# Retuned projection order, take lags and Pool placement in the pipelined two-layer Mamba stack

A Trainium2 kernel in raw Bass, reviewed for correctness before it was run.

## The reference

~~~python
import numpy as np
import jax
import jax.numpy as jnp
def _softmax(x, axis=-1):
    return jax.nn.softmax(x, axis=axis)
def _gelu(x):
    return jax.nn.gelu(x, approximate=True)
def _silu(x):
    return jax.nn.silu(x)
def _sigmoid(x):
    return jax.nn.sigmoid(x)
def _layernorm(x, axis=-1, eps=1e-05):
    m = jnp.mean(x, axis=axis, keepdims=True)
    v = jnp.var(x, axis=axis, keepdims=True)
    return (x - m) / jnp.sqrt(v + eps)
def _scatter_add(tgt, idx, src, axis=0):
    return tgt.at[idx].add(src)
def _segment_sum(src, seg, n):
    return jax.ops.segment_sum(src, seg, n)
kernel_name = 'mk_sandwich_d1_jaxref_r2_cdaef4'
def setup_inputs(seed: int=0):
    np.random.seed(seed)
    _w = jnp.asarray
    def _L0_attn_setup():
        import jax, jax.numpy as jnp
        import numpy as np
        N_LAYERS = 2
        D_MODEL = 512
        EXPAND = 2
        D_INNER = EXPAND * D_MODEL
        D_STATE = 16
        D_CONV = 4
        DT_RANK = (D_MODEL + 15) // 16
        BATCH = 2
        SEQ = 512
        def _mamba_block(x, W_in, w_c, b_c, W_x, W_dt, b_dt, A_log, Dp, W_out):
            xz = jnp.einsum('bld,ed->ble', x, W_in)
            xc, z = jnp.split(xz, 2, axis=-1)
            xc = xc.transpose(0, 2, 1)
            xc = jax.lax.conv_general_dilated(xc, w_c, window_strides=(1,), padding=[(D_CONV - 1, 0)], dimension_numbers=('NCH', 'OIH', 'NCH'), feature_group_count=D_INNER) + b_c[None, :, None]
            u = jax.nn.silu(xc).transpose(0, 2, 1)
            x_dbl = jnp.einsum('bld,ed->ble', u, W_x)
            dt, Bm, Cm = jnp.split(x_dbl, [DT_RANK, DT_RANK + D_STATE], axis=-1)
            delta = jax.nn.softplus(jnp.einsum('blr,dr->bld', dt, W_dt) + b_dt)
            A = -jnp.exp(A_log)
            dA = jnp.exp(jnp.einsum('bld,dn->bldn', delta, A))
            dBu = jnp.einsum('bld,bln,bld->bldn', delta, Bm, u)
            def step(h, inp):
                dA_t, dBu_t, C_t = inp
                h = dA_t * h + dBu_t
                return (h, jnp.einsum('bdn,bn->bd', h, C_t))
            h0 = jnp.zeros((x.shape[0], D_INNER, D_STATE), x.dtype)
            _, ys = jax.lax.scan(step, h0, (dA.transpose(1, 0, 2, 3), dBu.transpose(1, 0, 2, 3), Cm.transpose(1, 0, 2)))
            y = ys.transpose(1, 0, 2) + u * Dp
            y = y * jax.nn.silu(z)
            return jnp.einsum('bld,od->blo', y, W_out)
        def _forward(x, in_proj_w, conv_w, conv_b, x_proj_w, dt_proj_w, dt_proj_b, A_log, D, out_proj_w):
            residual = x
            for i in range(N_LAYERS):
                x = _mamba_block(x, in_proj_w[i], conv_w[i], conv_b[i], x_proj_w[i], dt_proj_w[i], dt_proj_b[i], A_log[i], D[i], out_proj_w[i])
            return x + residual
        key = jax.random.key(seed)
        ks = jax.random.split(key, 8)
        x = jax.random.normal(ks[0], (BATCH, SEQ, D_MODEL), jnp.float32)
        in_proj_w = jax.random.normal(ks[1], (N_LAYERS, 2 * D_INNER, D_MODEL), jnp.float32) * 0.02
        conv_w = jax.random.normal(ks[2], (N_LAYERS, D_INNER, 1, D_CONV), jnp.float32) * 0.2
        conv_b = jnp.zeros((N_LAYERS, D_INNER), jnp.float32)
        x_proj_w = jax.random.normal(ks[3], (N_LAYERS, DT_RANK + 2 * D_STATE, D_INNER), jnp.float32) * 0.02
        dt_proj_w = jax.random.normal(ks[4], (N_LAYERS, D_INNER, DT_RANK), jnp.float32) * 0.1
        dt_proj_b = jnp.full((N_LAYERS, D_INNER), float(np.log(np.expm1(0.01))), jnp.float32)
        A_log = jnp.tile(jnp.log(jnp.arange(1, D_STATE + 1, dtype=jnp.float32))[None, None, :], (N_LAYERS, D_INNER, 1))
        D = jnp.ones((N_LAYERS, D_INNER), jnp.float32)
        out_proj_w = jax.random.normal(ks[5], (N_LAYERS, D_MODEL, D_INNER), jnp.float32) * 0.02
        return {'x': x, 'in_proj_w': in_proj_w, 'conv_w': conv_w, 'conv_b': conv_b, 'x_proj_w': x_proj_w, 'dt_proj_w': dt_proj_w, 'dt_proj_b': dt_proj_b, 'A_log': A_log, 'D': D, 'out_proj_w': out_proj_w}
    _L0_attn_in = _L0_attn_setup()
    def _L0_ffn_setup():
        import jax, jax.numpy as jnp
        import numpy as np
        LN_EPS = 1e-05
        NORM_EPS = 1e-12
        def _layernorm(x, gamma, beta):
            mu = x.mean(axis=-1, keepdims=True)
            var = ((x - mu) ** 2).mean(axis=-1, keepdims=True)
            return (x - mu) * jax.lax.rsqrt(var + LN_EPS) * gamma + beta
        def _l2norm(x, axis):
            n = jnp.sqrt((x ** 2).sum(axis=axis, keepdims=True))
            return x / jnp.maximum(n, NORM_EPS)
        key = jax.random.key(seed)
        ks = jax.random.split(key, 4)
        B, N, D, E, S, H = (64, 128, 512, 16, 16, 128)
        x = jax.random.normal(ks[0], (B, N, D), dtype=jnp.float32)
        mu = jax.random.normal(ks[1], (D, E, S), dtype=jnp.float32) / np.sqrt(D)
        w1 = jax.random.normal(ks[2], (E, D, H), dtype=jnp.float32) * np.sqrt(2.0 / D)
        w2 = jax.random.normal(ks[3], (E, H, D), dtype=jnp.float32) * np.sqrt(2.0 / (H + D))
        return {'x': x, 'ln_gamma': jnp.ones((D,), jnp.float32), 'ln_beta': jnp.zeros((D,), jnp.float32), 'mu': mu, 'scale': jnp.ones((1,), jnp.float32), 'w1': w1, 'b1': jnp.zeros((E, H), jnp.float32), 'w2': w2, 'b2': jnp.zeros((E, D), jnp.float32)}
    _L0_ffn_in = _L0_ffn_setup()
    _d = {'L0_attn_x': _L0_attn_in['x'], 'L0_attn_in_proj_w': _L0_attn_in['in_proj_w'], 'L0_attn_conv_w': _L0_attn_in['conv_w'], 'L0_attn_conv_b': _L0_attn_in['conv_b'], 'L0_attn_x_proj_w': _L0_attn_in['x_proj_w'], 'L0_attn_dt_proj_w': _L0_attn_in['dt_proj_w'], 'L0_attn_dt_proj_b': _L0_attn_in['dt_proj_b'], 'L0_attn_A_log': _L0_attn_in['A_log'], 'L0_attn_D': _L0_attn_in['D'], 'L0_attn_out_proj_w': _L0_attn_in['out_proj_w'], 'L0_ffn_ln_gamma': _L0_ffn_in['ln_gamma'], 'L0_ffn_ln_beta': _L0_ffn_in['ln_beta'], 'L0_ffn_mu': _L0_ffn_in['mu'], 'L0_ffn_scale': _L0_ffn_in['scale'], 'L0_ffn_w1': _L0_ffn_in['w1'], 'L0_ffn_b1': _L0_ffn_in['b1'], 'L0_ffn_w2': _L0_ffn_in['w2'], 'L0_ffn_b2': _L0_ffn_in['b2']}
    _x0 = _d['L0_attn_x']
    _d['L0_attn_x'] = jax.random.normal(jax.random.fold_in(jax.random.key(seed), 1), (1, 8192, 512), dtype=_x0.dtype)
    del _x0
    return _d
def reference(L0_attn_x, L0_attn_in_proj_w, L0_attn_conv_w, L0_attn_conv_b, L0_attn_x_proj_w, L0_attn_dt_proj_w, L0_attn_dt_proj_b, L0_attn_A_log, L0_attn_D, L0_attn_out_proj_w, L0_ffn_ln_gamma, L0_ffn_ln_beta, L0_ffn_mu, L0_ffn_scale, L0_ffn_w1, L0_ffn_b1, L0_ffn_w2, L0_ffn_b2):
    def _L0_attn_ref(x, in_proj_w, conv_w, conv_b, x_proj_w, dt_proj_w, dt_proj_b, A_log, D, out_proj_w):
        import jax, jax.numpy as jnp
        import numpy as np
        N_LAYERS = 2
        D_MODEL = 512
        EXPAND = 2
        D_INNER = EXPAND * D_MODEL
        D_STATE = 16
        D_CONV = 4
        DT_RANK = (D_MODEL + 15) // 16
        BATCH = 2
        SEQ = 512
        def _mamba_block(x, W_in, w_c, b_c, W_x, W_dt, b_dt, A_log, Dp, W_out):
            xz = jnp.einsum('bld,ed->ble', x, W_in)
            xc, z = jnp.split(xz, 2, axis=-1)
            xc = xc.transpose(0, 2, 1)
            xc = jax.lax.conv_general_dilated(xc, w_c, window_strides=(1,), padding=[(D_CONV - 1, 0)], dimension_numbers=('NCH', 'OIH', 'NCH'), feature_group_count=D_INNER) + b_c[None, :, None]
            u = jax.nn.silu(xc).transpose(0, 2, 1)
            x_dbl = jnp.einsum('bld,ed->ble', u, W_x)
            dt, Bm, Cm = jnp.split(x_dbl, [DT_RANK, DT_RANK + D_STATE], axis=-1)
            delta = jax.nn.softplus(jnp.einsum('blr,dr->bld', dt, W_dt) + b_dt)
            A = -jnp.exp(A_log)
            dA = jnp.exp(jnp.einsum('bld,dn->bldn', delta, A))
            dBu = jnp.einsum('bld,bln,bld->bldn', delta, Bm, u)
            def step(h, inp):
                dA_t, dBu_t, C_t = inp
                h = dA_t * h + dBu_t
                return (h, jnp.einsum('bdn,bn->bd', h, C_t))
            h0 = jnp.zeros((x.shape[0], D_INNER, D_STATE), x.dtype)
            _, ys = jax.lax.scan(step, h0, (dA.transpose(1, 0, 2, 3), dBu.transpose(1, 0, 2, 3), Cm.transpose(1, 0, 2)))
            y = ys.transpose(1, 0, 2) + u * Dp
            y = y * jax.nn.silu(z)
            return jnp.einsum('bld,od->blo', y, W_out)
        def _forward(x, in_proj_w, conv_w, conv_b, x_proj_w, dt_proj_w, dt_proj_b, A_log, D, out_proj_w):
            residual = x
            for i in range(N_LAYERS):
                x = _mamba_block(x, in_proj_w[i], conv_w[i], conv_b[i], x_proj_w[i], dt_proj_w[i], dt_proj_b[i], A_log[i], D[i], out_proj_w[i])
            return x + residual
        return _forward(x, in_proj_w, conv_w, conv_b, x_proj_w, dt_proj_w, dt_proj_b, A_log, D, out_proj_w)
    def _L0_ffn_ref(x, ln_gamma, ln_beta, mu, scale, w1, b1, w2, b2):
        import jax, jax.numpy as jnp
        import numpy as np
        LN_EPS = 1e-05
        NORM_EPS = 1e-12
        def _layernorm(x, gamma, beta):
            mu = x.mean(axis=-1, keepdims=True)
            var = ((x - mu) ** 2).mean(axis=-1, keepdims=True)
            return (x - mu) * jax.lax.rsqrt(var + LN_EPS) * gamma + beta
        def _l2norm(x, axis):
            n = jnp.sqrt((x ** 2).sum(axis=axis, keepdims=True))
            return x / jnp.maximum(n, NORM_EPS)
        B, N, D = x.shape
        _, E, S = mu.shape
        xn = _layernorm(x, ln_gamma, ln_beta)
        x_unit = _l2norm(xn, axis=-1)
        mu_unit = _l2norm(mu, axis=0)
        logits = jnp.einsum('bnd,des->bnes', x_unit * scale, mu_unit)
        dispatch = jax.nn.softmax(logits, axis=1)
        combine = jax.nn.softmax(logits.reshape(B, N, E * S), axis=-1).reshape(B, N, E, S)
        slot_in = jnp.einsum('bnd,bnes->besd', xn, dispatch)
        h = jax.nn.gelu(jnp.einsum('besd,edh->besh', slot_in, w1) + b1[None, :, None, :], approximate=False)
        slot_out = jnp.einsum('besh,ehd->besd', h, w2) + b2[None, :, None, :]
        out = jnp.einsum('besd,bnes->bnd', slot_out, combine)
        return out
    x = L0_attn_x
    x = x + _layernorm(_L0_attn_ref(_layernorm(x, axis=-1), L0_attn_in_proj_w, L0_attn_conv_w, L0_attn_conv_b, L0_attn_x_proj_w, L0_attn_dt_proj_w, L0_attn_dt_proj_b, L0_attn_A_log, L0_attn_D, L0_attn_out_proj_w), axis=-1)
    x = x + _layernorm(_L0_ffn_ref(_layernorm(x, axis=-1), L0_ffn_ln_gamma, L0_ffn_ln_beta, L0_ffn_mu, L0_ffn_scale, L0_ffn_w1, L0_ffn_b1, L0_ffn_w2, L0_ffn_b2), axis=-1)
    return x
_drawn_inputs = setup_inputs
def setup_inputs(seed=0):
    import zlib
    import numpy as np
    out = dict(_drawn_inputs(seed))
    spreads = {'L0_attn_conv_b': (0.0, 0.1),
     'L0_attn_dt_proj_b': (-4.600165843963623, 0.2),
     'L0_attn_D': (1.0, 0.2),
     'L0_ffn_ln_gamma': (1.0, 0.2),
     'L0_ffn_ln_beta': (0.0, 0.1),
     'L0_ffn_b1': (0.0, 0.1),
     'L0_ffn_b2': (0.0, 0.1)}
    factors = {}
    for name, (base, spread) in spreads.items():
        noise = np.random.default_rng([zlib.crc32(name.encode()), seed]).standard_normal(out[name].shape)
        drawn = base * np.exp(spread * noise) if base else spread * noise
        out[name] = jnp.asarray(drawn.astype(out[name].dtype))
    for name, factor in factors.items():
        out[name] = (out[name] * factor).astype(out[name].dtype)
    return out
~~~

## The kernel before

This version passed the check below.

Parts that the change does not touch are left out, as marked.

~~~python
from contextlib import ExitStack
import concourse.bass as bass
from concourse import mybir
ALU = mybir.AluOpType
ACT = mybir.ActivationFunctionType
AX_X = mybir.AxisListType.X
F32 = mybir.dt.float32
P = 128
D_MODEL = 512
D_INNER = 1024
STATES = 16
TAPS = 4
RANK = 32
SEQ = 8192
LAYERS = 2
T = 512
J = T // P
NC = SEQ // T
KD = D_MODEL // P
NB = D_INNER // P
HB = NB // 2
GROUPS = 2 * STATES
SCANS = GROUPS * HB
XD = RANK + 2 * STATES
PAR = STATES + TAPS + 3
LN_EPS = 1e-5
NORM_EPS = 1e-12
EXPERTS = 16
SLOTS = 256
HID = 128
RING = 2
ORDER = [('conv_half', 0, 0), ('conv_half', 1, 0), ('delta', 4, 0), ('conv', 0, 8), ('conv_half', 2, 0), ('delta',
         5, 0), ('conv', 1, 0), ('conv_half', 3, 0), ('delta', 6, 0), ('conv', 2, 0), ('delta', 7, 0), ('conv_half',
         4, 0), ('conv', 3, 0), ('conv_half', 5, 0), ('conv', 4, 0), ('conv_half', 6, 0), ('conv', 5, 0),
         ('conv_half', 7, 0), ('conv', 6, 0), ('conv', 7, 0), ('norm', 0, 0), ('out', 0, 0), ('norm', 1, 8), ('norm', 2, 0),
         ('x_proj', 0, 0), ('norm', 3, 0), ('turn_c', 0, 0), ('out', 1, 0), ('delta_next', 0, 0),
         ('delta_next', 1, 0), ('out', 2, 0), ('delta_next', 2, 0), ('delta_next', 3, 4), ('out', 3, 0), ('gate', 0,
         4), ('gate', 1, 0), ('gate', 2, 0), ('gate', 3, 0), ('gate', 4, 0), ('gate', 5, 0), ('gate', 6, 0),
         ('gate', 7, 0)]
PRODUCTS = {"delta": 1, "conv_half": KD, "conv": TAPS, "out": NB, "x_proj": NB, "delta_next": 1, "turn_c": 1, "gate": KD, "norm": 1}
SLOTS_BODY = GROUPS * HB
PAIRS = SLOTS_BODY // 2
TAKE_LAG, TAPS_LEAD, XDBL_LAG, CONV_LAG, PROD_LAG = 3, 2, 3, 3, 2
TAKE_LATER = {('out', 0): -1, ('gate', 0): 1, ('gate', 2): 2, ('delta_next', 0): -1, ('conv', 5): -1, ('delta', 5): -1}
SILU_LATER = (4, 4, 1, 1)
V_SUM_AT = (10, 10, 10, 10, 10, 10, 10, 9, 9, 9, 10, 10, 10, 10, 10, 9)
JOIN_AT = (41, 72)
W_AT = {13: ('sum', 2), 16: ('product', 2), 20: ('sum', 3), 23: ('product', 3), 47: ('sum_next', 0), 51:
        ('product_next', 0), 55: ('sum_next', 1), 59: ('product_next', 1)}
HEAD_AT = {24: ('exponent', 1), 28: ('state', 1), 56: ('exponent_next', 0), 61: ('state_next', 0)}
HEAD_EXP_AT = {51: ('exp', 1), 117: ('exp_next', 0)}
BFIRST_AT = 24
NORM_SLOTS = (10, 11, 13, 14, 20, 22, 25, 27, 28, 30, 31, 51, 52, 53, 56)
NORM_STEPS = [("sum", j) for j in range(J)] + [("mean", 0)] + [("square", j) for j in range(J)] + [("log", 0), ("rstd", 0)] + [
              ("scale", j) for j in range(J)]
NORM_AT = dict(zip(NORM_SLOTS, NORM_STEPS))
BIAS_AT = 22
NORM_AHEAD = 2
NOT_FIRST = ("out",)
NOT_LAST = ("conv_half", "conv", "x_proj", "delta_next", "turn_c")
Y_AT = ((116, 118, 122, 124), (20, 28, 36, 44))
DIAG_AT = {106: (0, 0), 110: (0, 1), 119: (0, 2), 121: (0, 3), 12: (1, 0), 17: (1, 1), 26: (1, 2), 34: (1, 3)}
U_LOAD_AT = {25: [(0, 0)], 26: [(0, 1)], 30: [(0, 2)], 31: [(0, 3)], 3: [(1, 0)], 4: [(1, 1)], 7: [(1, 2)], 9: [(1, 3)]}
U_STORE_AT = {12: 0, 18: 1}
TURNS = 2
SUM_LAG = 1
H_RING = 3
B_RING = 2
DEC_RING = 4
BU_RING = 3
def turn_tiles():
    order, carried = [[] for _ in range(SLOTS_BODY)], []
    for s in range(SLOTS_BODY):
        k, j = divmod(s - SUM_LAG, J)
        order[s].append(("state", (k - 1) % GROUPS, j))
        if k < 1:
            carried.append(order[s][-1])
        for hf in range(2):
            if s in Y_AT[hf]:
                order[s].append(("y", hf, Y_AT[hf].index(s)))
                if hf == 1:
                    carried.append(order[s][-1])
    return order, carried
TURN_AT, CARRIED = turn_tiles()
WEIGHT = {"x_proj": 1.1, "delta": 1.25, "delta_next": 1.25, "turn_c": 0.5, "norm": 0.5, "state": 0.55, "y": 1.6}
def timetable():
    room = [-sum(WEIGHT[tile[0]] for tile in tiles_at) for tiles_at in TURN_AT]
    whole = sum(PRODUCTS[kind] * WEIGHT.get(kind, 1.0) for kind, _, _ in ORDER) - sum(room)
    room = [r + whole / (SLOTS_BODY - 3) for r in room]
    slot, left, end_of = 0, room[0], {}
    work, take = [[] for _ in range(SLOTS_BODY)], [[] for _ in range(2 * SLOTS_BODY)]
    for i, (kind, x, earliest) in enumerate(ORDER):
        if kind == "conv":
            earliest = max(earliest, end_of["conv_half", x] + CONV_LAG + TAKE_LATER.get(("conv_half", x), 0))
        if kind == "x_proj":
            earliest = end_of["conv", NB - 1] + TAKE_LATER.get(("conv", NB - 1), 0) + TAKE_LAG + SILU_LATER[1] + 4
        if kind in ("turn_c", "delta_next"):
            earliest = end_of["x_proj", 0] + XDBL_LAG + TAKE_LATER.get(("x_proj", 0), 0)
        slots = []
        for q in range(PRODUCTS[kind]):
            while left < WEIGHT.get(kind, 1.0) / 2 or slot < earliest:
                slot += 1
                left = min(left, 1.0) + room[slot]
            slots.append(slot)
            left -= WEIGHT.get(kind, 1.0)
        for at in sorted(set(slots)):
            lo = slots.index(at)
            work[at].append((kind, x, i, lo, lo + slots.count(at)))
        end = end_of[kind, x] = slots[-1]
        late = end + TAKE_LAG + TAKE_LATER.get((kind, x), 0)
        if kind == "conv_half":
            take[late - TAPS_LEAD].append(("taps", x, i))
        take[late].append((kind, x, i))
        if kind.startswith("delta") and x % 2 == 1:
            for q, part in enumerate(("exp", "ln")):
                take[late + 1 + q].append((part + kind[5:], x // 2, i))
        if kind == "conv" and x % HB == HB - 1:
            take[late + SILU_LATER[x // HB]].append(("silu_u", x // HB, i))
        if kind == "gate" and x % HB == HB - 1:
            take[late + SILU_LATER[2 + x // HB]].append(("silu_z", x // HB, i))
    return work, take, end_of
WORK, TAKE, END_OF = timetable()
def tiles(first, last, norms):
    kept = [i for i, (kind, _, _) in enumerate(ORDER)
            if not (first and kind in NOT_FIRST or last and kind in NOT_LAST or kind == "norm" and not norms)]
    return {i: n for n, i in enumerate(kept)}, len(kept)
PROJ_PROLOGUE = NB + 1 + 1 + HB + NORM_AHEAD * KD
V_AT = (0, 3)
HALF_Q = STATES // 2
V_BUFFER = (0, 1, 2, 1, 2, 1, 2, 1, 2, 1, 0, 1, 0, 1, 0, 1)
def by_act(tile):
    return tile[0] == "state" and tile[2] == V_AT[tile[1] % 2]
def emptied_before(q):
    old = max(o for o in range(-len(V_BUFFER), q) if V_BUFFER[o] == V_BUFFER[q])
    pair = old % len(V_BUFFER)
    return ("join", pair // HALF_Q) if pair % HALF_Q == 0 else ("pair", pair), old < 0
V_TAKE = [[] for _ in range(SLOTS_BODY)]
for slot, tiles_at in enumerate(TURN_AT):
    V_TAKE[min(slot + PROD_LAG, SLOTS_BODY - 1)].extend(tile for tile in tiles_at if by_act(tile))
HALF_C = STATES // 2
C_AT = (108, 10)
class Turns:
    def __init__(self, order):
        self.order = order
        self.index = {t: i for i, t in enumerate(self.order)}
        self.by_dve, self.by_act, dve, act = {}, {}, 0, 0
        for t in self.order:
            self.by_dve[t], self.by_act[t] = dve, act
            if by_act(t):
                act += 1
            else:
                dve += 1
        self.n_dve, self.n_act = dve, act
        self.before, self.at_end = {}, [None] * TURNS
        for t in self.order:
            self.before[t], self.at_end[BANK[t]] = self.at_end[BANK[t]], t
def sums():
    at, carried = [[] for _ in range(PAIRS)], []
    for q in range(GROUPS // 2):
        mine = [(4 * q + V_SUM_AT[q], ("pair", q))] if q % HALF_Q else []
        if q % HALF_Q == HALF_Q - 1:
            mine.append((JOIN_AT[q // HALF_Q], ("join", q // HALF_Q)))
        for p, op in mine:
            at[p % PAIRS].append(op)
            if p >= PAIRS:
                carried.append(op)
    return at, carried
SUM_AT, SUMS_CARRIED = sums()
SUMS = [op for at in SUM_AT for op in at]
SUMS_FIRST = [op for op in SUMS if op not in SUMS_CARRIED]
EVERY = [tile for slot in TURN_AT for tile in slot]
BANK = {tile: i % TURNS for i, tile in enumerate(EVERY)}
ALL_TURNS, FIRST_TURNS, END_TURNS = Turns(EVERY), Turns([tile for tile in EVERY if tile not in CARRIED]), Turns(CARRIED)
TURN_TILES, TURN_FIRST = len(ALL_TURNS.order), len(FIRST_TURNS.order)
C_SCAN, C_HS, C_BU, C_XC, C_Z, C_Y, C_W, C_PROJ, C_TURN, C_PROD, C_DEC = 8, H_RING, PAIRS, NB, 2, NB, NB, 8, 8, 8, SLOTS_BODY
class Kind:
    def __init__(self, layer, at_start=False, at_end=False, over=False, norms=False):
        self.layer = layer
        self.first, self.last = at_start and layer == 0, at_end and layer == LAYERS - 1
        self.enters, self.leaves = at_start and layer > 0, at_end and layer < LAYERS - 1
        self.layer_before = layer - self.enters
        self.layer_next = layer + self.leaves
        self.norms = norms
        self.place, self.n_tiles = tiles(self.first, self.last, norms)
        self.turns = FIRST_TURNS if self.first else END_TURNS if over else ALL_TURNS
        self.sums = SUMS_FIRST if self.first else SUMS_CARRIED if over else SUMS
    def has(self, what):
        return not (self.first and what in NOT_FIRST or self.last and what in NOT_LAST or what == "norm" and not self.norms)
def all_chunks(eng, run):
    for layer in range(LAYERS):
        start, end = layer * NC, layer * NC + NC - 1
        run(start, Kind(layer, at_start=True, norms=layer == 0))
        for G in range(start + 1, end):
            run(G, Kind(layer, norms=G + NORM_AHEAD < NC))
        run(end, Kind(layer, at_end=True))
PROJ_BASE = [PROJ_PROLOGUE]
all_chunks(None, lambda G, kind: PROJ_BASE.append(PROJ_BASE[G] + kind.n_tiles))
def proj_base(G, kind):
    return PROJ_BASE[G]
def turn_base(G, kind):
    return 0 if kind.first else G * TURN_TILES + (TURN_FIRST - TURN_TILES)
def dve_base(G, kind):
    return 0 if kind.first else G * ALL_TURNS.n_dve + (FIRST_TURNS.n_dve - ALL_TURNS.n_dve)
def act_base(G, kind):
    return 0 if kind.first else G * ALL_TURNS.n_act + (FIRST_TURNS.n_act - ALL_TURNS.n_act)
def sum_base(G, kind):
    return 0 if kind.first else G * len(SUMS) + (len(SUMS_FIRST) - len(SUMS))
def mamba_stack(nc, ctx, d, rstd, nmr):
    def sb(name, shape):
        return ctx.enter_context(nc.sbuf_tensor(name, shape, F32))
    def ps(name, shape):
        return ctx.enter_context(nc.psum_tensor(name, shape, F32))
    def sem(name):
        return ctx.enter_context(nc.semaphore(name))
    w_in = sb("w_in", [P, KD, 2 * D_INNER])
    w_out = sb("w_out", [P, NB, D_MODEL])
    w_x = sb("w_x", [P, NB, XD])
    w_dt = sb("w_dt", [XD + 1, D_INNER])
    par = sb("par", [P, PAR, NB])
    neg_a = sb("neg_a", [P, STATES, NB])
    conv_diag = sb("conv_diag", [P, 2, TAPS, P])
    d_diag = sb("d_diag", [P, 2, P])
    u_back = sb("u_back", [P, 2, T])
    ident = sb("ident_m", [P, P])
    zeros = sb("zeros_m", [P, NB * 3])
    x_conv = sb("x_conv", [P, KD, T])
    x_gate = sb("x_gate", [P, KD, T])
    conv_in = sb("conv_in", [P, 2, 3 + T])
    halo = sb("halo", [P, NB, 3])
    u = sb("u", [P, NB, T])
    delta = sb("delta", [P, NB, T])
    w = sb("w", [P, NB, T])
    zy = sb("zy", [P, NB, T])
    xdbl = sb("xdbl", [P, T])
    c_next = sb("c_next", [P, J, STATES])
    c_now = sb("c_now", [P, J, STATES])
    b_rep = sb("b_rep", [P, B_RING, T])
    bu = sb("bu", [P, BU_RING, 2, T])
    h = sb("h", [P, H_RING, HB, T])
    h_last = sb("h_last", [P, GROUPS * HB])
    h_first = sb("h_first", [P, 2, STATES, HB])
    a_first = sb("a_first", [P, STATES, HB])
    b_first = sb("b_first", [P, STATES])
    prod = sb("prod", [P, 3, 2, HB * P])
    acc = sb("acc", [P, 2, J, HB * P])
    stage = sb("stage", [P, T])
    spare = sb("spare_m", [P, 1])
    neg_mean = sb("neg_mean", [P, J])
    spread = sb("spread", [P, J])
    eps = sb("eps_m", [P, 1])
# ... lines 251 to 307 left out
    G_END = LAYERS * NC
# ... lines 309 to 323 left out
    PROLOGUE_NORMED = C_PROJ + KD + NB + KD
    LAST_NORM = ORDER.index(("norm", KD - 1, 0))
    @block.sync
    def _(sp):
# ... lines 328 to 375 left out
        def load_u(G, kind, hf, b):
            X = G - hf
# ... lines 378 to 383 left out
        def body(G, kind, before_last=False):
            new = kind.layer + 1
            next_but_one = kind.layer_next if not before_last else new
            for k in range(GROUPS):
                load_b(G, k)
                if k == BFIRST_AT and not kind.last:
                    load_first(G + 1)
                if k in U_STORE_AT and kind.has("conv"):
                    store_u(G + 1, U_STORE_AT[k])
                for hf, b in U_LOAD_AT.get(k, []):
# ... lines 394 to 448 left out
    def _(pe):
        pe.wait_ge(ident_set, 2)
        def parts(out, operands, part, count):
# ... lines 452 to 454 left out
            if part[1] == count:
                mm.then_inc(proj_full, 1)
        def conv_half(out, X, layer, b, part):
            if b == 0 and part[0] == 0:
                pe.wait_ge(conv_weights_in, layer * 32 + 32)
# ... lines 460 to 463 left out
            parts(out, lambda k: (w_in[:, k, b * P:(b + 1) * P], x_conv[:, k, :]), part, KD)
        def conv(out, X, b, part):
            if part[0] == 0:
                pe.wait_ge(convin_set, X * NB + (b + 1 + C_XC))
            parts(out, lambda k: (conv_diag[:, b % 2, k, :], conv_in[:, b % 2, k:k + T]), part, TAPS)
        def x_proj(out, X, layer, part):
            if part[0] == 0:
                pe.wait_ge(xproj_weights_in, layer * 16 + 16)
                pe.wait_ge(u_set, X * 2 + 2)
            parts(out, lambda b: (w_x[:, b, :], u[:, b, :]), part, NB)
        def gate(out, G, layer, b, part):
            if b == 0 and part[0] == 0:
                pe.wait_ge(gate_weights_in, layer * 16 + 16)
                pe.wait_ge(xgate_in, G * 16 + 16)
            parts(out, lambda k: (w_in[:, k, D_INNER + b * P:D_INNER + (b + 1) * P], x_gate[:, k, :]), part, KD)
        def out_proj(out, ydone, layer, o, part):
# ... lines 480 to 484 left out
            else:
                parts(out, lambda b: (zy[:, b, o * P:(o + 1) * P], w_out[:, b, :]), part, NB)
        def turn_c(out, X):
            pe.wait_ge(xdbl_set, X + 1)
            for j in range(J):
# ... lines 490 to 525 left out
        def turn_tile(G, kind, tile):
            what, x, j = tile
            out = turn_bank(G, kind, tile)
            if what == "state":
                turn_states(out, G - (tile in CARRIED), x, j)
            if what == "y":
# ... lines 532 to 546 left out
        for b in range(NB):
            conv_half(prologue_bank(n), X, 0, b, (0, KD))
            n += 1
        for k in range(KD):
            turn_rows(prologue_bank(n), 1, k)
            n += 1
        x_proj(prologue_bank(n), X, 0, (0, NB))
        n += 1
        turn_c(prologue_bank(n), X)
        n += 1
        for b in range(HB):
            delta_proj(prologue_bank(n), X, 0, b)
            n += 1
        def body(G, kind):
            for s in range(SLOTS_BODY):
# ... lines 562 to 564 left out
                for what, x, i, lo, hi in WORK[s]:
                    if not kind.has(what):
                        continue
                    out = bank(G, kind, i) if lo == 0 else proj[:, kind.place[i] % RING, :]
                    if what == "delta":
                        delta_proj(out, G, kind.layer, x)
                    if what == "delta_next":
                        delta_proj(out, G + 1, kind.layer_next, x)
                    if what == "conv_half":
                        conv_half(out, G + 1, kind.layer_next, x, (lo, hi))
                    if what == "conv":
                        conv(out, G + 1, x, (lo, hi))
                    if what == "out":
                        ydone = dve_base(G, kind) + (kind.turns.by_dve["y", 1, HB - 1] + 1 + C_TURN)
                        out_proj(out, ydone, kind.layer_before, x, (lo, hi))
                    if what == "norm":
                        turn_rows(out, G + NORM_AHEAD, x)
                    if what == "x_proj":
                        x_proj(out, G + 1, kind.layer_next, (lo, hi))
                    if what == "turn_c":
                        turn_c(out, G + 1)
                    if what == "gate":
                        gate(out, G, kind.layer, x, (lo, hi))
        all_chunks(pe, body)
        end = Kind(LAYERS - 1, over=True)
# ... lines 590 to 596 left out
    def _(act):
# ... lines 598 to 619 left out
        def set_d(G, kind, hf, b):
            X = G - hf
# ... lines 622 to 628 left out
        def taps(layer, b):
            if b == 0:
                act.wait_ge(conv_weights_in, layer * 32 + 32)
            for k in range(TAPS):
                act.activation(conv_diag[:, b % 2, k, :], ident[:], ACT.Copy, scale=par[:, STATES + k, b:b + 1])
        def conv_half(src, freed, X, b):
            act.wait_ge(proj_done, freed)
            if b < 2 and X > 0:
# ... lines 637 to 640 left out
            act.copy(halo[:, b, :], src[:, T - 3:T]).then_inc(proj_done, 1)
        def conv(src, X, b):
            act.wait_ge(w_set, X * NB + (b + 1))
            act.wait_ge(u_stored, ((X - 1) * 2 + b // HB + 1) * 16)
            act.activation(u[:, b, :], src, ACT.Identity, bias=par[:, conv_bias, b:b + 1]).then_inc(proj_done, 1)
        def silu_u(freed, hf):
            act.wait_ge(proj_done, freed)
            act.activation(u[:, hf * HB:hf * HB + HB, :], u[:, hf * HB:hf * HB + HB, :], ACT.Silu).then_inc(u_set, 1)
            exp_tables()
        def x_proj(src, X):
            act.wait_ge(b_stored, X * 16 + 16)
            if X > 0:
# ... lines 653 to 659 left out
            act.copy(spare[:], src[:, 0:1]).then_inc(proj_done, 1)
        def turn_c(src, X):
            act.copy(c_next[:], src.rearrange("p (j r) -> p j r", j=J)[:, :, RANK + STATES:XD]).then_inc(proj_done, 1)
        def delta_parts(src, X, b):
            if b % HB == 0:
                act.wait_ge(bu_set, X * PAIRS + (b // HB * (PAIRS // 2) - PAIRS // 2 + C_BU))
            act.activation(w[:, b, :], src, ACT.Abs)
            act.activation(delta[:, b, :], src, ACT.Relu).then_inc(proj_done, 1)
        def softplus_exp(X, freed, pair):
            act.wait_ge(proj_done, freed)
            act.activation(w[:, 2 * pair:2 * pair + 2, :], w[:, 2 * pair:2 * pair + 2, :], ACT.Exp, scale=-1.0).then_inc(exp_set, 1)
        def softplus_ln(X, pair):
            act.wait_ge(exp_set, X * HB + (pair + 1))
            act.activation(w[:, 2 * pair:2 * pair + 2, :], w[:, 2 * pair:2 * pair + 2, :], ACT.Ln, bias=1.0).then_inc(softplus_set, 1)
        def gate(src, b):
            act.copy(zy[:, b, :], src).then_inc(proj_done, 1)
        def silu_z(freed, hf):
# ... lines 677 to 679 left out
        def out_proj(src, freed, G, o):
# ... lines 681 to 683 left out
            act.dma_start(d["xt"][bass.ds(G + NC, 1), :, o, :].rearrange("a p t -> (a p) t"), stage[:]).then_inc(out_stored, 16)
        def norm(X, what, j):
            step = X * 11
            if what == "sum":
                if j == 0:
                    act.wait_ge(rows_in, X * 16 + 16)
# ... lines 690 to 720 left out
        def decay_of(G, kind, k, b):
# ... lines 722 to 724 left out
            if n == 0:
                act.wait_ge(delta_set, G * HB + (blk // 2 + 1))
            act.activation(decay[:, (G * SLOTS_BODY + s) % DEC_RING, 1:T], delta[:, blk, 1:T], ACT.Exp,
                           scale=neg_a[:, n, blk:blk + 1]).then_inc(decay_set, 1)
        def head(G, p):
# ... lines 730 to 735 left out
        def first_exp(n):
            act.wait_ge(exponent_set, n + 1)
            act.activation(a_first[:], a_first[:], ACT.Exp).then_inc(afirst_set, 1)
        def product(G, kind, tile):
            _, k, j = tile
            q, n = k // 2, k % STATES
# ... lines 742 to 764 left out
        for slot in NORM_AT:
            norm(0, *NORM_AT[slot])
        for k in range(KD):
            store_turned(first_tile(n), 0, k, n + 1 + C_PROJ)
            n += 1
        late = list(NORM_AT.values())
        for b in range(NB):
            if b > 1:
                act.wait_ge(first_conv, b - 1)
            conv_half(first_tile(n), n + C_PROJ, X, b)
            n += 1
            for what, j in late[b * 2:b * 2 + 2]:
                norm(1, what, j)
        act.wait_ge(first_conv, NB)
        for k in range(KD):
            store_turned(first_tile(n), 1, k, n + 1 + C_PROJ)
            n += 1
        for hf in range(2):
            act.wait_ge(first_conv, hf * HB + HB)
            silu_u(n + C_PROJ, hf)
        x_proj(first_tile(n), X)
        n += 1
        turn_c(first_tile(n), X)
        n += 1
        act.wait_ge(proj_done, n + C_PROJ)
# ... lines 790 to 798 left out
        def take_tiles(G, position, kind, now, behind):
            for what, x, i in TAKE[position]:
                if what.startswith("taps"):
                    if kind.has("conv_half"):
                        taps(kind.layer_next, x)
                    continue
                if not kind.has({"silu_u": "conv", "silu_z": "gate", "exp": "delta", "ln": "delta",
                                 "exp_next": "delta_next", "ln_next": "delta_next"}.get(what, what)):
                    continue
                place = kind.place[i] - (kind.n_tiles if behind else 0)
# ... lines 809 to 811 left out
                if what not in ("silu_u", "silu_z", "exp", "ln", "exp_next", "ln_next"):
                    act.wait_ge(proj_full, full)
                if what == "delta":
                    delta_parts(src, G, x)
                if what == "exp":
                    softplus_exp(G, freed + 1, x)
                if what == "ln":
                    softplus_ln(G, x)
                if what == "conv_half":
                    conv_half(src, freed, G + 1, x)
                if what == "conv":
                    conv(src, G + 1, x)
                if what == "silu_u":
                    silu_u(freed + 1, x)
                if what == "out":
                    out_proj(src, freed + 1, G - 1, x)
                if what == "norm":
                    store_turned(src, G + NORM_AHEAD, x, freed + 1)
                if what == "x_proj":
                    x_proj(src, G + 1)
                if what == "turn_c":
                    turn_c(src, G + 1)
                if what == "delta_next":
                    delta_parts(src, G + 1, x)
                if what == "exp_next":
                    softplus_exp(G + 1, freed + 1, x)
                if what == "ln_next":
                    softplus_ln(G + 1, x)
                if what == "gate":
                    gate(src, x)
                if what == "silu_z":
                    silu_z(freed + 1, x)
        def body(G, kind):
            if kind.enters:
                set_a(G, kind.layer)
            if kind.leaves:
                last_half = ORDER.index(("conv_half", NB - 1, 0))
                clear_halo(kind.layer + 1, proj_base(G - 1, Kind(kind.layer)) + (last_half + 1 + C_PROJ))
            for k in range(GROUPS):
                for b in range(HB):
# ... lines 852 to 856 left out
                    if s in HEAD_EXP_AT:
                        what, hf = HEAD_EXP_AT[s]
                        X = G + what.endswith("_next")
# ... lines 860 to 865 left out
                    for tile in V_TAKE[s]:
                        if tile in kind.turns.index:
                            product(G, kind, tile)
                    if s in DIAG_AT and (DIAG_AT[s][0] == 0 or not kind.first):
                        set_d(G, kind, *DIAG_AT[s])
                    if s == C_AT[1] and not kind.first:
                        act.wait_ge(x_done, dve_base(G, kind) + (kind.turns.by_dve["state", GROUPS - 1, 2] + 1 + C_TURN))
                        act.wait_ge(v_done, act_base(G, kind) + (kind.turns.by_act["state", GROUPS - 1, 3] + 1 + C_PROD))
                        take_c(1)
                    if s == C_AT[0] and not kind.last:
                        last = "state", STATES + HALF_C - 1, 2
                        act.wait_ge(x_done, dve_base(G, kind) + (kind.turns.by_dve[last] + 1 + C_TURN))
                        act.wait_ge(v_done, act_base(G, kind) + (kind.turns.by_act["state", last[1], 3] + 1 + C_PROD))
                        act.wait_ge(proj_done, proj_base(G, kind) + (kind.place[ORDER.index(("turn_c", 0, 0))] + 1 + C_PROJ))
                        take_c(0)
                    if kind.norms and s in NORM_AT:
                        norm(G + NORM_AHEAD, *NORM_AT[s])
                    if not kind.first:
                        take_tiles(G - 1, SLOTS_BODY + s, Kind(kind.layer_before), (G, kind), True)
# ... lines 885 to 889 left out
        for tile in CARRIED:
            if by_act(tile):
                product(G_END, Kind(LAYERS - 1, over=True), tile)
        for b in range(HB):
            set_d(G_END, Kind(LAYERS - 1, over=True), 1, b)
# ... lines 895 to 899 left out
    def _(pool):
# ... lines 901 to 922 left out
        def sum_delta(X, pair):
            lo = 2 * pair
            pool.wait_ge(softplus_set, X * HB + (pair + 1))
            pool.tensor_tensor(delta[:, lo:lo + 2, :], delta[:, lo:lo + 2, :], w[:, lo:lo + 2, :], ALU.add).then_inc(delta_set, 1)
        def product(X, pair):
            lo = 2 * pair
            pool.wait_ge(delta_set, X * HB + (pair + 1))
            pool.wait_ge(u_set, X * 2 + (pair * 2 // HB + 1))
            pool.tensor_tensor(w[:, lo:lo + 2, :], delta[:, lo:lo + 2, :], u[:, lo:lo + 2, :], ALU.mult).then_inc(w_set, 2)
        def inputs(G, k, pr):
            hf, n = divmod(k, STATES)
# ... lines 934 to 941 left out
        def first_exponent(X, hf):
# ... lines 943 to 945 left out
            pool.wait_ge(hfirst_set, 2 * X + hf)
            pool.tensor_tensor(a_first[:], neg_a[:, :, blks], delta[:, blks, 0].unsqueeze(1).to_broadcast([P, STATES, HB]),
                               ALU.mult).then_inc(exponent_set, 1)
        def first_state(X, hf):
# ... lines 950 to 969 left out
        def add_pair(G, kind, op):
            q, done = op[1], sum_base(G, kind) + kind.sums.index(op) + C_PROD
            pool.wait_ge(vsum_set, done)
            pool.wait_ge(v_done, scaled(G, kind, ("state", 2 * q + 1, V_AT[1]), op in SUMS_CARRIED))
            total = prod[:, V_BUFFER[q - q % HALF_Q]]
            pool.tensor_tensor(total, total, prod[:, V_BUFFER[q]], ALU.add).then_inc(vsum_set, 1)
        def join(G, kind, op):
            hf, done = op[1], sum_base(G, kind) + kind.sums.index(op) + C_PROD
            pool.wait_ge(vsum_set, done)
            last = "state", hf * STATES + STATES - 1, 2
            pool.wait_ge(x_done, dve_base(G, kind) + (kind.turns.by_dve[last] + 1 + C_TURN))
            both = acc[:, hf, V_AT[0]:V_AT[1] + 1:V_AT[1] - V_AT[0], :]
            pool.tensor_tensor(both, both, prod[:, V_BUFFER[hf * HALF_Q]], ALU.add).then_inc(vsum_set, 1)
        for pair in range(HB // 2):
            sum_delta(0, pair)
            product(0, pair)
        first_state(0, 0)
        def delta_w(G, what, pair):
            X = G + what.endswith("_next")
            if what.startswith("sum"):
                sum_delta(X, pair)
            else:
                product(X, pair)
        def body(G, kind):
            for p in range(PAIRS):
                what, pair = W_AT.get(p, ("", 0))
                if what and kind.has(what.replace("sum", "delta").replace("product", "delta")):
                    delta_w(G, what, pair)
                if p == BIAS_AT and kind.norms:
                    bias(G + NORM_AHEAD)
                if p in HEAD_AT:
                    what, hf = HEAD_AT[p]
                    X = G + what.endswith("_next")
                    if what.startswith("exponent") and X < G_END and X % NC > 0:
                        first_exponent(X, hf)
                    if what.startswith("state") and X < G_END:
                        first_state(X, hf)
                k, pr = divmod(p, 2)
# ... lines 1008 to 1021 left out
    def _(dve):
# ... lines 1023 to 1026 left out
        def scan(G, kind, p):
# ... lines 1028 to 1031 left out
            if pr == 0:
                dve.wait_ge(hlast_set, G * GROUPS + (k - H_RING + 1 + C_HS))
                old = "state", (k - H_RING) % GROUPS, J - 1
                if k >= H_RING or old in CARRIED and not kind.first:
                    dve.wait_ge(turn_full, turn_base(G, kind) + (kind.turns.index[old] + 1))
# ... lines 1037 to 1043 left out
        def add_state(G, kind, k, j):
            tile = "state", k, j
            hf, n = divmod(k, STATES)
            i = kind.turns.index[tile]
            dve.wait_ge(turn_full, turn_base(G, kind) + (i + 1))
            scalar, src, out = c_now[:, j, n:n + 1], turn[:, BANK[tile], :], acc[:, hf, j, :]
            if k == 0 or k == HALF_C:
                dve.wait_ge(c_set, 2 * G + (k // HALF_C + 1))
            first, before = False, ("state", k - 1 - by_act(("state", k - 1, j)), j)
            if before[1] < hf * STATES:
                first = True
# ... lines 1055 to 1074 left out
        def body(G, kind):
            for s in range(SLOTS_BODY):
                if s % 2 == 0:
                    scan(G, kind, s // 2)
                for tile in TURN_AT[s]:
                    what, x, at = tile
                    if tile in kind.turns.index and what == "state" and not by_act(tile):
                        add_state(G, kind, x, at)
                    if tile in kind.turns.index and what == "y":
# ... lines 1084 to 1096 left out
        for tile in CARRIED:
            if tile[0] == "state" and not by_act(tile):
                add_state(G_END, Kind(LAYERS - 1, over=True), tile[1], tile[2])
            if tile[0] == "y":
                gate_y(G_END, Kind(LAYERS - 1, over=True), tile)
LOWEST = -3.4e38
# ... lines 1103 to 1109 left out
def makers(nc, ctx, tag):
    def sb(name, shape):
        return ctx.enter_context(nc.sbuf_tensor(name + tag, shape, F32))
    def ps(name, shape):
        return ctx.enter_context(nc.psum_tensor(name + tag, shape, F32))
    def sem(name):
        return ctx.enter_context(nc.semaphore(name + tag))
# ... lines 1117 to 1133 left out
TINY = NORM_EPS * NORM_EPS
# ... lines 1135 to 1601 left out
def moe_combine(nc, ctx, d, ident, e, slot_out, den_sq, shift, x1, x1_in):
# ... lines 1603 to 1616 left out
    H = J // 2
# ... lines 1618 to 1731 left out
def build(nc, x, in_w, par, x_w, dt_w, out_w, mu, gamma_t, beta_t, scale, w1, b1, w2, b2, out):
# ... lines 1733 to 1735 left out
    for name, shape in (("xt", [(LAYERS + 1) * NC, P, KD, T]), ("b_rows", [LAYERS * NC, STATES, T]), ("b_row_first", [LAYERS * NC, STATES]), ("u_rows", [LAYERS * NC, P, NB, T]),
                        ("x1", [NC, P, J, D_MODEL]), ("xh", [NC, P, J, D_MODEL])):
        d[name] = nc.dram_tensor(name, shape, F32, kind="Internal").ap()
    with ExitStack() as whole:
        rstd = whole.enter_context(nc.sbuf_tensor("rstd_x", [P, NC * J], F32))
        nmr = whole.enter_context(nc.sbuf_tensor("nmr_x", [P, NC * J], F32))
        with ExitStack() as ctx:
            mamba_stack(nc, ctx, d, rstd, nmr)
        def kept(name, shape):
            return whole.enter_context(nc.sbuf_tensor(name, shape, F32))
# ... lines 1746 to 1754 left out
        x1_in = [whole.enter_context(nc.semaphore(f"x1_in{n}")) for n in range(4)]
# ... lines 1756 to 1759 left out
def kernel(**inputs):
# ... lines 1761 to 1788 left out
    for name, v in arrays.items():
        v = _np.ascontiguousarray(v)
        ins[f"in_{name}_dram"] = v
        args.append(nc.dram_tensor(f"in_{name}_dram", v.shape, _mybir.dt.from_np(v.dtype), kind="ExternalInput").ap())
    args.append(nc.dram_tensor("out_0_dram", (SEQ, D_MODEL), F32, kind="ExternalOutput").ap())
# ... lines 1794 to 1797 left out
~~~

## The change

The change retunes the software pipeline of a chunk body. It moves `('out', 1, 0)` ahead of `x_proj` to fill the PE time before the second half of `u` is ready, puts norms 2 and 3 after `x_proj`, and lets `turn_c` and the first two `delta_next` tiles follow directly. Both SiLU steps get longer lags. The Pool work that prepares the next chunk (`sum_next`, `product_next`, `exponent_next`, `state_next`) moves a few pairs earlier. The arithmetic is unchanged.

~~~diff
--- before.py
+++ after.py
@@ -31,24 +31,24 @@
 RING = 2
 ORDER = [('conv_half', 0, 0), ('conv_half', 1, 0), ('delta', 4, 0), ('conv', 0, 8), ('conv_half', 2, 0), ('delta',
          5, 0), ('conv', 1, 0), ('conv_half', 3, 0), ('delta', 6, 0), ('conv', 2, 0), ('delta', 7, 0), ('conv_half',
          4, 0), ('conv', 3, 0), ('conv_half', 5, 0), ('conv', 4, 0), ('conv_half', 6, 0), ('conv', 5, 0),
-         ('conv_half', 7, 0), ('conv', 6, 0), ('conv', 7, 0), ('norm', 0, 0), ('out', 0, 0), ('norm', 1, 8), ('norm', 2, 0),
-         ('x_proj', 0, 0), ('norm', 3, 0), ('turn_c', 0, 0), ('out', 1, 0), ('delta_next', 0, 0),
+         ('conv_half', 7, 0), ('conv', 6, 0), ('conv', 7, 0), ('norm', 0, 0), ('out', 0, 0), ('norm', 1, 8),
+         ('out', 1, 0), ('x_proj', 0, 0), ('norm', 2, 0), ('norm', 3, 0), ('turn_c', 0, 0), ('delta_next', 0, 0),
          ('delta_next', 1, 0), ('out', 2, 0), ('delta_next', 2, 0), ('delta_next', 3, 4), ('out', 3, 0), ('gate', 0,
          4), ('gate', 1, 0), ('gate', 2, 0), ('gate', 3, 0), ('gate', 4, 0), ('gate', 5, 0), ('gate', 6, 0),
          ('gate', 7, 0)]
 PRODUCTS = {"delta": 1, "conv_half": KD, "conv": TAPS, "out": NB, "x_proj": NB, "delta_next": 1, "turn_c": 1, "gate": KD, "norm": 1}
 SLOTS_BODY = GROUPS * HB
 PAIRS = SLOTS_BODY // 2
 TAKE_LAG, TAPS_LEAD, XDBL_LAG, CONV_LAG, PROD_LAG = 3, 2, 3, 3, 2
-TAKE_LATER = {('out', 0): -1, ('gate', 0): 1, ('gate', 2): 2, ('delta_next', 0): -1, ('conv', 5): -1, ('delta', 5): -1}
-SILU_LATER = (4, 4, 1, 1)
+TAKE_LATER = {('out', 0): -1, ('gate', 0): 1, ('gate', 2): 2, ('turn_c', 0): -1, ('conv', 5): -1, ('delta', 5): -1}
+SILU_LATER = (6, 6, 4, 4)
 V_SUM_AT = (10, 10, 10, 10, 10, 10, 10, 9, 9, 9, 10, 10, 10, 10, 10, 9)
 JOIN_AT = (41, 72)
-W_AT = {13: ('sum', 2), 16: ('product', 2), 20: ('sum', 3), 23: ('product', 3), 47: ('sum_next', 0), 51:
-        ('product_next', 0), 55: ('sum_next', 1), 59: ('product_next', 1)}
-HEAD_AT = {24: ('exponent', 1), 28: ('state', 1), 56: ('exponent_next', 0), 61: ('state_next', 0)}
+W_AT = {13: ('sum', 2), 16: ('product', 2), 20: ('sum', 3), 23: ('product', 3), 46: ('sum_next', 0), 49:
+        ('product_next', 0), 52: ('sum_next', 1), 56: ('product_next', 1)}
+HEAD_AT = {24: ('exponent', 1), 28: ('state', 1), 54: ('exponent_next', 0), 60: ('state_next', 0)}
 HEAD_EXP_AT = {51: ('exp', 1), 117: ('exp_next', 0)}
 BFIRST_AT = 24
 NORM_SLOTS = (10, 11, 13, 14, 20, 22, 25, 27, 28, 30, 31, 51, 52, 53, 56)
 NORM_STEPS = [("sum", j) for j in range(J)] + [("mean", 0)] + [("square", j) for j in range(J)] + [("log", 0), ("rstd", 0)] + [
~~~

## The check

The check is the build for the chip, then a run in the instruction-level simulator with its race detector on. The run must end, and the outputs must be finite and agree with the reference within bounds. The ways it can end:

A. it passes
B. a data race: two accesses to the same memory (SBUF, PSUM or DRAM) that nothing orders, a PSUM bank conflict among them
C. a semaphore race: a wait that different increments can meet, or an increment or clear that is not ordered with a wait and can change what the wait sees
D. deadlock or hang: instructions wait on each other for ever, whether the build finds the cycle, the simulator stops, or the run times out
E. NaN or inf turns up in an output or on the way
F. wrong values: finite, but they differ from the reference by more than the check allows
G. a read of memory that was never written or still holds another tile's data, or an access out of bounds
H. the build refuses the kernel: no space, an operand or instruction that the hardware rules do not allow, or a check of the builder such as low-precision accumulation
I. the chip stops the program with an error

## The review, before the run

No tensor, operand or formula changes, so the risk lies in the order of takes, the two-bank `proj` ring, and waits that now fall at other points of an in-order queue. `timetable()` was worked by hand: 1.31 units of room per slot, -0.29 at a `y` slot. Everything through norm 1 keeps its slot.

**New slots (first-last work, take on ACT).**
- out0 58-63, take 65; norm1 64, take 67; out1 64-70, take 73.
- x_proj 71-77, take 80; norm2 77, take 80; norm3 77 or 78 (`left` sits on the 0.25 threshold), take 80 or 81.
- turn_c 80, take 82; delta_next0 80, take 83; delta_next1 81, take 84; out2 81-87, take 90.
- delta_next2 88, take 91; delta_next3 89, take 92; out3 89-95, take 98.
- gates 96-123, takes 102, 104, 109, 110, 113, 116, 120, 126.

Everything ends below slot 128.

**Take order.** `proj_full` and `proj_done` count tiles in place order, so takes must not overtake. The sequence above is monotone. The new `('turn_c', 0): -1` gives 82, after norm3 in either rounding. Tiles sharing a slot are appended in ORDER sequence.

**Ring of two.** Tile n needs the take of tile n-2. ACT at slot t needs PE turn tiles up to t-2 (`PROD_LAG`), so a take at or below start+2 cannot close a cycle.
- Doubtful case: norm3 starting at 77 needs x_proj's take at 80. ACT-owned turn tiles sit at slots 76, 77, 84 and 85. ACT at 80 therefore needs only the tile of 77, if the elided PE lines issue turn tiles before WORK.
- The decay ring of 4 asks at slot 80 for the scan of 76, which is also behind PE.
- delta_next1 at 81 needs 82, and out2 at 81 needs 83. out3 at 89 needs 91, and gate4 at 108 needs 109. All hold.
- Bodies without norms, without `out`, and the last body were checked with compressed places. Tile counts stay 42, 38, 38 and 16, so bank parity is kept.

**u.** `silu_u` runs at 42 and 66. The stores at k=12 and 18 wait on it around slots 48 and 72. `x_proj` waits `u_set, X * 2 + 2`; its earliest slot of 70 includes the longer lag. Safe.

**delta and w.** `delta_parts` for block 0 waits `bu_set` for the first half of the current chunk, finished before slot 83. `ln_next` runs at 86 and 94. Pool sums sit at pairs 46 and 52 (slots 92 and 104) behind `softplus_set`. Products at 49 and 56 wait `delta_set` and `u_set`. Safe.

**Head of the next chunk.** `exponent_next` at 54 follows `sum_next 1` at 52. ACT exponentiates at slot 117 behind `exponent_set`. `state_next` at 60 follows `product_next 1` at 56. Pool at pair 60 waits on ACT 117, whose decay needs pair 56 only. No cycle.

**zy.** out3 is taken at 98 and gate0 at 102. `silu_z` falls at 114 and 130, before the `y` tiles at 116 and at slot 20 of the next body. Gate 7 is now taken inside its own body; `behind` still handles the SiLU at place -1.

**xdbl and c_next.** `turn_c` waits `xdbl_set`. The take at 82 lies between `C_AT` 10 and 108, and the copy at 108 waits `proj_done` by index. Safe.

**Stores.** out0 and out1 are eight slots apart on `stage`, with their relative order kept. The prologue's `first_conv` wait before `store_turned` suggests norm staging in `conv_in`. conv 6 and 7 are taken before it is reused.

**Least trusted.** The elided sync code probably waits for `LAST_NORM`. That take moved from 77 to 80 or 81, which needs `b_rep` of group 19. A fixed position at k=18 would now deadlock; 19 would not. Nothing shown places it at 18.

A 81%, B 4%, C 2%, D 8%, E 1%, F 2%, G 1%, H 1%, I 0%.

Forecast: A

## The result

The version passed the check. It also gave the right result on a Trainium2 chip.

## An earlier try

An earlier version of this change failed with a data race:

~~~text
PsumBankConflict: PSUM bank conflict (core 0): PE WRITE(proj) and the earlier Activation READ(proj) both use PSUM bank 7, partitions 0-31, and nothing orders them: the earlier instruction is Activation instruction #366 and engine PE is only synchronized with Activation instructions through #365. Two engines may not access one 2048-byte PSUM bank within the same 32-partition quadrant at the same time, reads included and whether or not their bytes overlap (here partitions 0-127 on Activation and 0-127 on PE): the bank is one single-ported RAM per partition and the hardware does not arbitrate. On trn2 the NEFF runs to completion and NRT reports TRAINIUM_NC_ERROR_TYPE_PSUM_COLLISION (NRT_EXEC_COMPLETED_WITH_ERR, code 1004), a colliding read can return corrupted data and a colliding Activation or DVE write is mostly dropped; measured for every pairing of a PE write, an Activation read or write and a DVE read or write in one block, clean across quadrants and across banks. Order the two with a semaphore wait, or put them on different banks. (neuron-cc's scheduler fences such pairs, in a pass concourse does not run; Tile serializes the accesses to each PSUM bank.)
[cut]
~~~

From that version to this one:

~~~diff
--- before.py
+++ after.py
@@ -35,25 +35,25 @@
          ('conv_half', 7, 0), ('conv', 6, 0), ('conv', 7, 0), ('norm', 0, 0), ('out', 0, 0), ('norm', 1, 8),
          ('out', 1, 0), ('x_proj', 0, 0), ('norm', 2, 0), ('norm', 3, 0), ('turn_c', 0, 0), ('delta_next', 0, 0),
          ('delta_next', 1, 0), ('out', 2, 0), ('delta_next', 2, 0), ('delta_next', 3, 4), ('out', 3, 0), ('gate', 0,
          4), ('gate', 1, 0), ('gate', 2, 0), ('gate', 3, 0), ('gate', 4, 0), ('gate', 5, 0), ('gate', 6, 0),
          ('gate', 7, 0)]
 PRODUCTS = {"delta": 1, "conv_half": KD, "conv": TAPS, "out": NB, "x_proj": NB, "delta_next": 1, "turn_c": 1, "gate": KD, "norm": 1}
 SLOTS_BODY = GROUPS * HB
 PAIRS = SLOTS_BODY // 2
 TAKE_LAG, TAPS_LEAD, XDBL_LAG, CONV_LAG, PROD_LAG = 3, 2, 3, 3, 2
-TAKE_LATER = {('out', 0): -1, ('gate', 0): 1, ('gate', 2): 2, ('delta_next', 0): -1, ('conv', 5): -1, ('delta', 5): -1}
-SILU_LATER = (6, 6, 2, 1)
+TAKE_LATER = {('out', 0): -1, ('gate', 0): 1, ('gate', 2): 2, ('turn_c', 0): -1, ('conv', 5): -1, ('delta', 5): -1}
+SILU_LATER = (6, 6, 4, 4)
 V_SUM_AT = (10, 10, 10, 10, 10, 10, 10, 9, 9, 9, 10, 10, 10, 10, 10, 9)
 JOIN_AT = (41, 72)
-W_AT = {13: ('sum', 2), 16: ('product', 2), 20: ('sum', 3), 23: ('product', 3), 47: ('sum_next', 0), 51:
-        ('product_next', 0), 55: ('sum_next', 1), 59: ('product_next', 1)}
-HEAD_AT = {24: ('exponent', 1), 28: ('state', 1), 56: ('exponent_next', 0), 61: ('state_next', 0)}
+W_AT = {13: ('sum', 2), 16: ('product', 2), 20: ('sum', 3), 23: ('product', 3), 46: ('sum_next', 0), 49:
+        ('product_next', 0), 52: ('sum_next', 1), 56: ('product_next', 1)}
+HEAD_AT = {24: ('exponent', 1), 28: ('state', 1), 54: ('exponent_next', 0), 60: ('state_next', 0)}
 HEAD_EXP_AT = {51: ('exp', 1), 117: ('exp_next', 0)}
 BFIRST_AT = 24
 NORM_SLOTS = (10, 11, 13, 14, 20, 22, 25, 27, 28, 30, 31, 51, 52, 53, 56)
 NORM_STEPS = [("sum", j) for j in range(J)] + [("mean", 0)] + [("square", j) for j in range(J)] + [("log", 0), ("rstd", 0)] + [
               ("scale", j) for j in range(J)]
 NORM_AT = dict(zip(NORM_SLOTS, NORM_STEPS))
 BIAS_AT = 22
 NORM_AHEAD = 2
 NOT_FIRST = ("out",)
~~~

## Which parts matter

Each of these was run through the same check:

- the change without its part at lines 35 to 36 (from `('conv_half', 7, 0), ('conv', 6, 0), ('conv', 7, 0), ('norm', 0, 0), (`) of the kernel before: was refused by the build ("IndexError: list index out of range /   line 122, in <module>: WORK, TAKE, END_OF = timetable() /   line 103, in timetable: left = min(left, 1.0) + room[slot]")
- the change without its part at lines 44 to 50 (from `TAKE_LATER = {('out', 0): -1, ('gate', 0): 1, ('gate', 2): 2, ('delta_`) of the kernel before: failed with a data race ("PsumBankConflict: PSUM bank conflict (core 0): PE WRITE(proj) and the earlier Activation READ(proj) both use PSUM bank 7, partitions 0-31, and nothing orders them: the earlier instruction is Activation instruction #366 and engine PE is only synchronized with Activation instructions through #365. Two engines may not access one 2048-byte PSUM bank within the same 32-partition quadrant at the same time, reads included and whether or not their bytes overlap (here partitions 0-127 on Activation and 0-127 on PE): the bank is one single-ported RAM per partition")

## Why

The arithmetic is unchanged, so the result rests on ordering, above all on one convention. `proj_full` and `proj_done` count tiles by place, so ACT must take the tiles in the order in which PE writes them. A bank of `proj` is reused every second tile (`proj[:, kind.place[i] % RING, :]`, `RING = 2`), and a bare count does not say which take raised it.

**Take order around `turn_c`.** The new ORDER puts `('delta_next', 0, 0)` directly after `('turn_c', 0, 0)`. `turn_c` must start at `end_of["x_proj", 0] + XDBL_LAG`. The skipped slots refill `left` to about 1.0 + 1.31 = 2.31 units. `turn_c` costs 0.5 and leaves 1.81. `delta_next` needs only 1.25 / 2, so both fall in one slot, 80 by the review's table. `delta_next` 1 finds about 0.56 left and moves to 81.

In this version `('turn_c', 0): -1` gives takes at 82 for `turn_c`, 83 for `delta_next` 0 and 84 for `delta_next` 1. Norm 3 is taken at 81 at the latest. The order is kept.

**The slip that breaks it.** With the old entry `('delta_next', 0): -1`, `delta_next` 0 is taken at 82 and `turn_c` at 83. ACT then raises `proj_done` in `act.activation(delta[:, b, :], src, ACT.Relu).then_inc(proj_done, 1)` before it has read the `turn_c` tile. `delta_next` 1 reuses the bank of `turn_c`, two tiles back. Its wait is met by the wrong take, and nothing orders PE's write after the read in `act.copy(c_next[:], ...)`.

Two runs agree with this. The earlier try, which had the new ORDER and the old `TAKE_LATER`, failed with "PE WRITE(proj) and the earlier Activation READ(proj)" on bank 7. The change without its part at lines 44 to 50 failed with the same words and the same instruction, #366. Their first two `SILU_LATER` values differ (6, 6 against 4, 4), so those did not decide it. `W_AT` and `HEAD_AT` place Pool work, which does not touch `proj`. The last two `SILU_LATER` values move only the SiLU of `z`, which runs after the gates of its half.

**The longer SiLU lag needs the new order.** With `SILU_LATER[1]` at 6, `x_proj` may start only at `late` of the last `conv` plus 6 + 4, slot 70 by the review's table. In the old ORDER only norm 2 stands between norm 1 and `x_proj`, so PE slots go idle. `left = min(left, 1.0) + room[slot]` throws unused room away, and the divisor `SLOTS_BODY - 3` allows little loss. The run without the ORDER part ended in "IndexError: list index out of range" at that line. Moving `('out', 1, 0)` ahead of `x_proj` fills those slots.

**`u`, `w` and `delta`.** For the readers shown, the later SiLU is covered by counts, not positions. `x_proj` waits `pe.wait_ge(u_set, X * 2 + 2)`. The earlier Pool sums wait on `softplus_set`, and the products on `delta_set` and `u_set`. While these steps keep their order among themselves, a wrong slot for one of them would stall or deadlock at these waits rather than read early.

**What is not settled.** No run changes `TAKE_LATER` alone, so the role of that line is deduced. The body of `bank()` is left out above, and Activation #365 and #366 cannot be mapped to source lines. Whether the new `W_AT`, `HEAD_AT` and last two `SILU_LATER` values are needed for correctness is not run.

## On a chip

This version gave the right result on a Trainium2 chip, so for this kernel that question is answered. Nothing shown says whether the simulator models the chip's own ScalarE table error, which the Trainium skill's ScalarE page measures at up to 165 ULP for `exp` on inputs in [1,2). Nothing shown gives the speed.

## The review in hindsight

The forecast of A was right. The deciding step was "`proj_full` and `proj_done` count tiles in place order, so takes must not overtake. The sequence above is monotone." With its table of slots and takes, that is the check which, by the deduction above, the earlier try and the run without lines 44 to 50 do not meet.

One weakness is real. The review discusses the new `('turn_c', 0): -1` only against norm 3 in front, though its monotone table also covers `delta_next` 0 behind it. It does not say that the removed `('delta_next', 0): -1` would have put the next tile, in the same slot 80, ahead of `turn_c`. From its own table that is 82 against 83.

It also gave the least trust to a left-out wait on `LAST_NORM`, with 8% on deadlock against 4% on a data race. The two runs shown that failed past the build both ended in a data race on `proj`. The concern about `LAST_NORM` did not come true.

## What to carry to other kernels

Where one counting semaphore frees a ring of buffers and the producer's wait counts tiles in the order in which they were produced, the consumer must release the tiles in that order. When tiles in such a schedule are reordered, recompute every per-tile lag exception: a -1 that was safe beside one neighbour can make a tile overtake another, and its increment then frees a PSUM bank still to be read. Recheck also that work moved into a wait and the length of that wait still fit the timetable, since here the build refused the new lags without the new ORDER.
